# A change to a kernel

A Trainium2 kernel in raw Bass. Each change is traced through the code before it is run; then its result is given, and at the end why.

## The inputs

From the reference program:

~~~python
kernel_name = 'mk_adj_preln_d4_adj_r2_f03cf6'
~~~

The reference program's inputs, by name, type and shape:

~~~text
x: float32 [4096, 128]
adj: float32 [4096, 4096]
L0_gnn_W: float32 [128, 128]
L0_gnn_b: float32 [128]
L1_gnn_W: float32 [128, 128]
L1_gnn_b: float32 [128]
L2_gnn_weight: float32 [128, 128]
L2_gnn_a_l: float32 [128]
L2_gnn_a_r: float32 [128]
L2_gnn_b: float32 [128]
L3_gnn_gat_W: float32 [3, 128, 128]
L3_gnn_gat_a: float32 [3, 256, 1]
L3_gnn_edge_Wih: float32 [384, 128]
L3_gnn_edge_Whh: float32 [384, 128]
L3_gnn_edge_bih: float32 [384]
L3_gnn_edge_bhh: float32 [384]
L3_gnn_node_Wih: float32 [384, 128]
L3_gnn_node_Whh: float32 [384, 128]
L3_gnn_node_bih: float32 [384]
L3_gnn_node_bhh: float32 [384]
~~~

## The kernel

This version passes the check below. Parts that the changes do not touch are left out, as marked.

~~~python
from contextlib import ExitStack
import concourse.bass as bass
from concourse import mybir
from concourse.alu_op_type import AluOpType as ALU
ACT = mybir.ActivationFunctionType
AX = mybir.AxisListType
F32 = mybir.dt.float32
F32R = mybir.dt.float32r
BF16 = mybir.dt.bfloat16
I32 = mybir.dt.int32
FP8 = mybir.dt.float8e4
P = 128
N = 4096
T = N // P
W = 512
C = N // W
Q = W // P
G = T // Q
UNIT = Q * W
HEADS = 3
EPS = 1e-5
SLOPE = 0.2
LN2 = 0.6931471805599453
WINDOWS = P // (3 * HEADS)
STEP = 120.0
LIFT = 78.0
VCOLS = 3 * HEADS * WINDOWS
ECOLS = 3 * 2 * HEADS + 1
EPAD = 32
SCORES = 2 * HEADS
RING_EDGE = 6
RING_OUT = 4
MASKS = 4
MLOADS = 8
GROUPS = 5
AHEAD = 2
GBUFS = 3
WINDOW_MIN = 2.3e-19
ROUND = 12582912.0
LN_STEPS = {"deg": 5, "agg0": 6, "agg1": 6, "gat": 11}
LN_ROOT = {"deg": 3, "agg0": 4, "agg1": 4, "gat": 9}
GAT_TAKEN = 5
U_STEPS = 7
EDGE_STEPS = 4
NORM_STEPS, NORM_SUMS, NORM_EXP = 18, 3, 15
PREP_HEAD, PREP_SIGN = 9, 8
SLOW_STEPS = 2 * HEADS + 1
CELL_A, CELL_STEPS = 3, 6
def at(c, step, off, size):
    if isinstance(c, int):
        return slice(step * c + off, step * c + off + size)
    return bass.ds(c * step + off, size)
class Steps:
    def __init__(self, eng, sem, k, c):
        self.eng, self.sem, self.k, self.base, self.n = eng, sem, k, c * k, 0
    def inc(self, instruction):
        self.n += 1
        instruction.then_inc(self.sem, 1)
    def link(self, instruction):
        self.inc(instruction)
        self.eng.wait_ge(self.sem, self.base + self.n)
    def done(self):
        assert self.n == self.k, (self.sem, self.n)
def over_chunks(eng, body):
    body(0, True)
    with eng.Fori(1, C) as c:
        body(c, False)
def build(nc, x_d, rows_d, cols_d, diag_d, w_d, gru_d, col_d, row_d, masks_d, out_d):
    with ExitStack() as ctx:
        def sb(name, shape, dt=F32):
            return ctx.enter_context(nc.sbuf_tensor(name, shape, dt))
        def sem(name):
            return ctx.enter_context(nc.semaphore(name))
        def shared(name, shape, dt):
            with nc.sbuf_tensor(name, shape, dt) as view:
                return view
        bank = [ctx.enter_context(nc.psum_tensor(f"bank{i}", [P, W], F32)) for i in range(8)]
        a_lo = shared("a_lo", [P, G * UNIT], F32R)
        ring = sb("ring", [P, G * UNIT])
        x = sb("x", [P, N])
        s_hi = shared("s_hi", [P, N], F32R)
        reg1 = sb("reg1", [P, N])
        s_lo = shared("s_lo", [P, N], F32R)
        reg2 = sb("reg2", [P, N])
        reg3 = sb("reg3", [P, N + T])
        reg4 = sb("reg4", [P, N + W])
        a_hi = shared("a_hi", [P, 8192], F32R)
        work = sb("work", [P, 8192])
        outT = sb("outT", [P, W])
        hn = sb("hn", [P, W])
        hT = sb("hT", [P, W])
        wts = sb("wts", [P, 10 * P])
        gru = sb("gru", [P, 4 * 3 * P])
        cols = sb("cols", [P, 21])
        diag = sb("diag", [P, T])
        ident = sb("ident", [P, P])
        ident_r = sb("ident_r", [P, P], F32R)
        ones = sb("ones", [P, P])
        offdiag = sb("offdiag", [P, P])
        select = sb("select", [P, ECOLS])
        ne0 = sb("ne0", [P, T])
        pick = sb("pick", [SCORES, SCORES * P])
        b2all = sb("b2all", [P, P])
        wel = sb("wel", [P, P])
        wlr = sb("wlr", [P, 2])
        wa = sb("wa", [P, SCORES])
        gb = sb("gb", [P, 8])
        dinv0 = sb("dinv0", [P, T])
        dinv1 = sb("dinv1", [P, T])
        stats = sb("stats", [P, Q * 6])
        mv = sb("mv", [P, Q * 2])
        rstd = sb("rstd", [P, 3 * Q])
        bnst = sb("bnst", [P, C * 6])
        bnmv = sb("bnmv", [P, 6])
        elr = sb("elr", [P, 2 * T])
        el02 = sb("el02", [P, T])
        er02 = sb("er02", [P, T])
        er08 = sb("er08", [P, T])
        den = sb("den", [P, 4 * Q])
        esum = sb("esum", [P, Q * SCORES])
        e6 = sb("e6", [P, T * SCORES])
        d_e = sb("d_e", [P, T * HEADS])
        cnt = sb("cnt", [P, T])
        top = sb("top", [P, 20])
        flag = sb("flag", [1, 1], I32)
        c0 = sb("c0", [P, 3 * HEADS])
        wconst = sb("wconst", [P, 2 * WINDOWS])
        inv32 = sb("inv32", [P, 1])
        shift = sb("shift", [P, HEADS * WINDOWS])
        gd = sb("gd", [P, 7 * Q * HEADS])
        nr = sb("nr", [P, Q * SCORES])
        w0t, w1t, w2, w2t = (wts[:, i * P:(i + 1) * P] for i in range(4))
        gat_w = [wts[:, (4 + k) * P:(5 + k) * P] for k in range(HEADS)]
        gat_wt = [wts[:, (7 + k) * P:(8 + k) * P] for k in range(HEADS)]
        def gate_w(cell, hidden, gate):
            i = (2 * cell + hidden) * 3 + gate
            return gru[:, i * P:(i + 1) * P]
        rows = reg4[0:1, 0:2 * P]
        degp = reg4[:, 512:512 + 2 * T]
        deg = reg4[:, 1024:1024 + 7 * T]
        def gunit(g):
            b = g % GBUFS
            return work[:, b * UNIT:(b + 1) * UNIT]
        xw = reg3[:, :].rearrange("p (t f) -> p t f", f=P + 1)
        def gat_acc(c, i):
            b = (0, 5)[c % 2] + i // 2
            return bank[b][:, (i % 2) * 256:(i % 2) * 256 + P + 1]
        SP = 7168
        sp_all = work[:, SP:SP + T * EPAD // 2].bitcast(BF16)
        sm_all = work[:, SP + T * EPAD // 2:SP + T * EPAD].bitcast(BF16)
        ucut = work[:, 6144:6144 + 2 * Q * SCORES]
        def plus_minus(region, b):
            both = region[:, b * (UNIT // 2):(b + 1) * (UNIT // 2)]
            return both[:, 0:UNIT // 4].bitcast(FP8), both[:, UNIT // 4:UNIT // 2].bitcast(FP8), both.bitcast(FP8)
        made = [plus_minus(work, b) for b in range(MASKS)]
        sums_sb = work[:, 4096:4096 + W]
        temps = ring[:, RING_EDGE * UNIT:G * UNIT]
        e_temps = [temps[:, i * W:(i + 1) * W] for i in range(6)]
        kept = [plus_minus(ring[:, RING_OUT * UNIT:G * UNIT], b) for b in range(MLOADS)]
        VB = Q * HEADS * WINDOWS
        dsum, dok, dwin, dsel = (work[:, 4608 + i * VB:4608 + (i + 1) * VB] for i in range(4))
        VT = T * HEADS * WINDOWS
        vtmp = [work[:, i * VT:(i + 1) * VT] for i in range(3)]
        vp = reg3[:, 0:T * VCOLS // 2].bitcast(BF16)
        vm = reg3[:, N // 2:N // 2 + T * VCOLS // 2].bitcast(BF16)
        def tiles(t):
            b = t % GROUPS
            return work[:, b * HEADS * W:(b + 1) * HEADS * W]
        def guard(c, k):
            return reg3[:, ((c % 2) * HEADS + k) * W:((c % 2) * HEADS + k + 1) * W]
        nmask = reg3[:, 6 * W:7 * W]
        slow = reg3[:, 7 * W:8 * W]
        grows = reg4[0:SCORES, :]
        spare = ring[:, RING_OUT * UNIT:G * UNIT]
        rden = spare[:, 0:HEADS * W]
        nk = spare[:, 3 * W:6 * W]
        n_temps = [spare[:, (6 + i) * W:(7 + i) * W] for i in range(6)]
        res = spare[:, 12 * W:13 * W]
        s_passed = sem("waits_passed")
        s_const, s_xin = sem("constants_loaded"), sem("x_loaded")
        s_rows = [sem(f"row_tile_loaded{i}") for i in range(4)]
        s_unit = [sem(f"unit_loaded{i}") for i in range(G)]
        s_pc, s_dc, s_pw, s_dw = sem("pool_constants"), sem("dve_constants"), sem("weights_made"), sem("weights_kept")
        s_degd, s_dega, s_degs = sem("degree_half_dve"), sem("degree_half_act"), sem("degree_steps")
        s_degr = sem("degree_root")
        NODE = ("deg", "agg0", "agg1", "gat")
        s_ln, s_root, s_hturn, s_hT, s_proj, s_pkeep = (
            {p: sem(f"{p}_{what}") for p in NODE}
            for what in ("norm_steps", "norm_root", "h_turned", "hT_kept", "projected", "projection_kept"))
        s_pkeep_act = sem("agg1_projection_kept_act")
        s_scale = {p: sem(f"{p}_scale_steps") for p in ("agg0", "agg1")}
        s_bnstat = sem("bn_statistics")
        s_bn, s_bnroot, s_bnnorm, s_bnturn = sem("bn_steps"), sem("bn_root"), sem("bn_normalised"), sem("bn_turned")
        s_ahi, s_alo = ({p: sem(f"{p}_unit_{what}") for p in ("agg0", "agg1")} for what in ("high", "low"))
        PASSES = ("agg0", "agg1", "gat", "edge", "norm", "out")
        s_mm = {p: sem(f"{p}_unit_multiplied") for p in PASSES}
        s_sum, s_turn = ({p: sem(f"{p}_{what}") for p in ("agg0", "agg1", "edge", "norm")}
                         for what in ("sum_kept", "sum_turned"))
        s_e02 = sem("gat_exponentials")
        s_gmax, s_grelu, s_gexp, s_gy = sem("gat_max"), sem("gat_relu"), sem("gat_exp"), sem("gat_weights")
        s_gmm = s_mm["gat"]
        s_hkept = sem("gat_h_kept")
        s_fix = {p: sem(f"{p}_diagonal_cleared") for p in ("edge", "out")}
        s_mask = sem("edge_masks")
        s_stored = [sem(f"masks_stored{b}") for b in range(MASKS)]
        s_mload = [sem(f"masks_loaded{b}") for b in range(MLOADS)]
        s_ee, s_prep, s_ptop, s_vexp = sem("edge_steps"), sem("prep_steps"), sem("prep_top"), sem("prep_exp")
        s_flag = sem("flag_ready")
        s_ne, s_nexp, s_nturn, s_nrow = sem("norm_steps"), sem("norm_exp"), sem("norm_rows_turned"), sem("norm_rows_kept")
        s_relu, s_clamp, s_exp = sem("out_first_clamped"), sem("out_clamped"), sem("out_exp")
        s_y, s_used = sem("out_weights"), sem("out_tile_used")
        s_slow = sem("out_negative_steps")
        s_gg, s_ggk, s_rr, s_rrk = sem("guards_spread"), sem("guards_kept"), sem("dens_spread"), sem("dens_kept")
        s_nk, s_es = sem("out_sums_kept"), sem("edge_support")
        s_src, s_gm, s_ga, s_gv, s_ct, s_res = ({p: sem(f"{p}_{what}") for p in ("edge", "out")}
                                                for what in ("cell_source", "gates_multiplied", "gates_tanh",
                                                             "gates_steps", "cell_turned", "result"))
        s_store = sem("out_stored")
        def hold(eng):
            eng.sem_inc(s_passed, 1)
        SLOTS = {"agg0": G, "agg1": G, "gat": G, "edge": RING_EDGE, "out": RING_OUT}
        arrival, landed = {}, [0] * G
        for p in SLOTS:
            for n in range(C * G):
                landed[n % SLOTS[p]] += 16
                arrival[p, n] = landed[n % SLOTS[p]]
        def loaded(p, c, g):
            n = c * G + g
            return s_unit[n % SLOTS[p]], arrival[p, n]
        def ring_at(p, g, off=0, size=UNIT, c=0):
            slot = (c * G + g) % SLOTS[p]
            return slice(slot * UNIT + off, slot * UNIT + off + size)
        def unit_read(p, n):
            return (s_y, (n + 1) * Q) if p == "out" else (s_mm[p], n + 1)
        PARTS = ("edge", "out")
        GUARD_BANKS, DEN_BANKS = (4, 6, 7), (5, 6, 7)
# ... lines 237 to 251 left out
            def load(p, n):
                slot = n % SLOTS[p]
                if slot in user:
                    sp.wait_ge(*unit_read(*user[slot]))
                else:
                    sp.wait_ge(s_degd, T - 3 + slot // 2)
                    sp.wait_ge(s_dega, T - 3 + slot // 2)
                user[slot] = (p, n)
                sp.dma_start(ring[:, slot * UNIT:(slot + 1) * UNIT],
                             cols_d[n * P:(n + 1) * P, :]).then_inc(s_unit[slot], 16)
            def store_masks(n):
                sp.wait_ge(s_mask, n + 1)
                sp.dma_start(masks_d[n * P:(n + 1) * P, :], made[n % MASKS][2]).then_inc(s_stored[n % MASKS], 16)
            def load_masks(n):
                b = n % MLOADS
                if n >= MLOADS:
                    sp.wait_ge(s_mm["norm"], n - MLOADS + 1)
                elif b < MLOADS // 2:
                    sp.wait_ge(s_mm["edge"], C * G)
                else:
                    sp.wait_ge(s_ct["edge"], C)
                sp.dma_start(kept[b][2], masks_d[n * P:(n + 1) * P, :]).then_inc(s_mload[b], 16)
# ... lines 274 to 293 left out
        def _(pool):
            pool.memset(ident[:, :], 0.0).then_inc(s_pc, 1)
            pool.memset(ones[:, :], 1.0).then_inc(s_pc, 1)
            pool.memset(grows[:, N:N + W], 0.0).then_inc(s_pc, 1)
            pool.wait_ge(s_pc, 3)
            pool.affine_select(out=ident[:, :], in_=ident[:, :], compare_op=ALU.not_equal, fill=1.0,
                               base=0, pattern=[[-1, P]], channel_multiplier=1).then_inc(s_pc, 1)
        @block.scalar
        def _(act):
            def root(p, c):
                act.wait_ge(s_ln[p], c * LN_STEPS[p] + LN_ROOT[p])
                act.activation(rstd[:, Q:2 * Q], rstd[:, 0:Q], ACT.Sqrt).then_inc(s_root[p], 1)
            def keep_hT(p, c, first, func):
                act.wait_ge(s_hturn[p], c + 1)
                if not first:
                    act.wait_ge(s_proj[p], c)
                elif p != "deg":
                    act.wait_ge(s_proj[NODE[NODE.index(p) - 1]], C)
                act.activation(hT[:, :], bank[3][:, :], func).then_inc(s_hT[p], 1)
            def deg_body(c, first):
                for s in range(4):
                    act.wait_ge(s_rows[s], c * 16 + 16)
                    if s or not first:
                        act.wait_ge(s_dega, c * 4 + s)
                    act.activation(work[:, 0:N // 2], ring[:, s * N + N // 2:(s + 1) * N], ACT.Copy,
                                   accum_out=degp[:, at(c, 2 * Q, 2 * s + 1, 1)]).then_inc(s_dega, 1)
                    if s == 0:
                        root("deg", c)
                    if s == 2:
                        keep_hT("deg", c, first, ACT.Relu)
# ... lines 324 to 326 left out
            def project_keep(p, c):
                act.wait_ge(s_proj[p], c + 1)
                if p == "agg0":
                    act.activation(reg3[:, at(c, W, 0, W)], bank[4][:, :], ACT.Identity,
                                   bias=cols[:, 0:1]).then_inc(s_pkeep[p], 1)
                else:
                    act.activation(xw[:, at(c, Q, 0, Q), 0:P], bank[4][:, :].rearrange("p (q f) -> p q f", q=Q), ACT.Copy)
                    act.activation(reg4[:, at(c, W, 0, W)], bank[5][:, :], ACT.Copy,
                                   scale=1 - SLOPE).then_inc(s_pkeep_act, 1)
            for p in ("agg0", "agg1"):
                def finish_hT(p, c):
                    act.wait_ge(s_hturn[p], c)
                    act.wait_ge(s_proj["deg" if p == "agg0" else "agg0"], C)
                    act.wait_ge(s_proj[p], c - 1)
                    act.activation(hT[:, :], bank[3][:, :], ACT.Relu).then_inc(s_hT[p], 1)
                def keep_sum(p, c):
                    act.wait_ge(s_mm[p], c * G)
                    if c > 1:
                        act.wait_ge(s_turn[p], c - 1)
                    elif p == "agg1":
                        act.wait_ge(s_bnturn, C)
                    act.activation(outT[:, :], bank[(c - 1) % 2][:, :], ACT.Copy).then_inc(s_sum[p], 1)
# ... lines 349 to 384 left out
            def store_hT(c):
                act.wait_ge(s_hturn["gat"], c)
                act.activation(reg2[:, at(c, W, -W, W)], bank[3][:, :], ACT.Copy).then_inc(s_hT["gat"], 1)
            def keep_h(c):
                act.wait_ge(s_ln["gat"], c * LN_STEPS["gat"])
                act.activation(reg1[:, at(c, W, -W, W)], hn[:, :], ACT.Relu).then_inc(s_hkept, 1)
            for c in range(C):
                for g in range(G):
# ... lines 393 to 416 left out
            def keep_edge(c):
                act.wait_ge(s_mm["edge"], c * G)
                if c > 1:
                    act.wait_ge(s_turn["edge"], c - 1)
                else:
                    act.wait_ge(s_gy, G * C)
                act.activation(sums_sb, bank[(c - 1) % 2][:, :], ACT.Copy).then_inc(s_sum["edge"], 1)
                if c > 1:
                    act.wait_ge(s_gm["edge"], c - 1)
                act.activation(e_temps[0], bank[2 + (c - 1) % 2][:, :], ACT.Copy).then_inc(s_src["edge"], 1)
            def gates(p, c):
                gr, gz = (e_temps if p == "edge" else n_temps)[1:3]
                b = 4 * PARTS.index(p)
                act.wait_ge(s_gm[p], c)
                if c > 1:
                    act.wait_ge(s_gv[p], (c - 1) * CELL_STEPS)
                act.activation(gr, bank[5][:, :], ACT.Tanh, bias=gb[:, b:b + 1], scale=0.5)
                act.activation(gz, bank[6][:, :], ACT.Tanh, bias=gb[:, b + 1:b + 2], scale=0.5).then_inc(s_ga[p], 1)
            def candidate(p, c):
                gn, gt = (e_temps if p == "edge" else n_temps)[3:5]
                act.wait_ge(s_gv[p], (c - 1) * CELL_STEPS + CELL_A)
                act.activation(gn, gt, ACT.Tanh).then_inc(s_ga[p], 1)
            for c in range(1, C):
                keep_edge(c)
                gates("edge", c)
                candidate("edge", c)
            keep_edge(C)
            act.wait_ge(s_prep, PREP_HEAD + 2)
            act.activation(vtmp[1], vtmp[1], ACT.Exp).then_inc(s_vexp, 1)
            gates("edge", C)
            act.wait_ge(s_prep, PREP_HEAD + PREP_SIGN + 2)
            act.activation(vtmp[1], vtmp[1], ACT.Exp).then_inc(s_vexp, 1)
            candidate("edge", C)
            def keep_norm(c):
                act.wait_ge(s_mm["norm"], c * G)
                if c > 1:
                    act.wait_ge(s_turn["norm"], c - 1)
                act.activation(outT[0:VCOLS, :], bank[(c - 1) % 2][0:VCOLS, :], ACT.Copy).then_inc(s_sum["norm"], 1)
            def guards(c):
                act.wait_ge(s_ne, (c - 1) * NORM_STEPS + NORM_EXP)
                act.activation(gd[:, 5 * Q * HEADS:6 * Q * HEADS], gd[:, 4 * Q * HEADS:5 * Q * HEADS],
                               ACT.Exp).then_inc(s_nexp, 1)
            def guard_rows(c):
                act.wait_ge(s_nturn, c)
                act.activation(grows[:, at(c, W, -W, W)], bank[3 if c < C else 0][0:SCORES, :], ACT.Copy).then_inc(s_nrow, 1)
            for c in range(1, C):
                keep_norm(c)
                guards(c)
                guard_rows(c)
            keep_norm(C)
            def keep_guards(c):
                act.wait_ge(s_gg, c + 1)
                if c == 0:
                    act.wait_ge(s_mm["norm"], G * C)
                if c > 1:
                    act.wait_ge(s_clamp, (c - 1) * T)
                    act.wait_ge(s_relu, (c - 1) * T)
                for k in range(HEADS):
                    last = act.activation(guard(c, k), bank[GUARD_BANKS[k]][:, :], ACT.Copy)
                last.then_inc(s_ggk, 1)
            def keep_dens(c):
                act.wait_ge(s_rr, c + 1)
                if c:
                    act.wait_ge(s_nk, HEADS * c)
                for k in range(HEADS):
                    last = act.activation(rden[:, k * W:(k + 1) * W], bank[DEN_BANKS[k]][:, :], ACT.Copy)
                last.then_inc(s_rrk, 1)
            def keep_edge_support(c):
                act.wait_ge(s_es, c)
                if c > 1:
                    act.wait_ge(s_gm["out"], c - 1)
                act.activation(n_temps[0], bank[0][:, :], ACT.Copy, scale=1.0 / HEADS).then_inc(s_src["out"], 1)
            def store(c):
                act.wait_ge(s_res["out"], c)
                act.dma_start(out_d.rearrange("(t p) f -> p t f", p=P)[:, at(c, Q, -Q, Q), :],
                              res.rearrange("p (t f) -> p t f", f=P)).then_inc(s_store, 16)
            def first_clamp(n):
                c, t = n // T, n % T
                if t == 0:
                    act.wait_ge(s_ggk, c + 1)
                if n >= GROUPS:
                    act.wait_ge(s_used, n + 1 - GROUPS)
                act.activation(tiles(n)[:, 0:W], guard(c, 0), ACT.Relu, bias=ne0[:, t:t + 1]).then_inc(s_relu, 1)
            keep_guards(0)
            first_clamp(0)
            for c in range(C):
                for t in range(T):
                    n = c * T + t
                    if c == 0 and t == 6:
                        guards(C)
                    if c == 0 and t == 8:
                        guard_rows(C)
                    if t == 10 and c + 1 < C:
                        keep_guards(c + 1)
                    if c and t == 8:
                        keep_edge_support(c)
                    if c and t == 17:
                        gates("out", c)
                    if c and t == 20:
                        candidate("out", c)
                    if c and t == 28:
                        store(c)
                    if t == 30:
                        keep_dens(c)
                    if n + 1 < C * T:
                        first_clamp(n + 1)
                    act.wait_ge(s_clamp, n + 1)
                    act.wait_ge(s_relu, n + 1)
                    act.activation(tiles(n), tiles(n), ACT.Exp, scale=-1.0).then_inc(s_exp, 1)
            keep_edge_support(C)
            gates("out", C)
            candidate("out", C)
            store(C)
            act.wait_ge(s_store, 16 * C)
        @block.vector
        def _(dve):
            def spread(ap, n, axis=2):
                shape = [P, ap.shape[1]]
                shape.insert(axis, n)
                return ap.unsqueeze(axis).to_broadcast(shape)
            s = Steps(dve, s_dc, 2, 0)
            dve.memset(inv32[:, :], 1.0 / 32)
            for b in range(WINDOWS):
                dve.memset(wconst[:, b:b + 1], STEP * b + LIFT)
                dve.memset(wconst[:, WINDOWS + b:WINDOWS + b + 1], float(WINDOWS - b))
            dve.wait_ge(s_pc, 4)
            dve.tensor_scalar(offdiag[:, :], ident[:, :], -1.0, 1.0, ALU.mult, ALU.add)
            dve.tensor_copy(ident_r[:, :], ident[:, :])
            s.inc(dve.tensor_copy(pick[:, :].rearrange("p (r m) -> p r m", r=SCORES),
                                  ident[0:SCORES, 0:SCORES].unsqueeze(2).to_broadcast([SCORES, SCORES, P])))
            dve.tensor_reduce(select[:, :], ident[:, :].rearrange("p (q m) -> p m q", q=Q)[:, 0:ECOLS, :],
                              AX.X, ALU.add)
            dve.wait_ge(s_const, 16 * 5)
            for cell in range(2):
                bi, bh = 9 + 6 * cell, 12 + 6 * cell
                dve.tensor_tensor(gb[:, 4 * cell:4 * cell + 2], cols[:, bi:bi + 2], cols[:, bh:bh + 2], ALU.add)
                dve.tensor_copy(gb[:, 4 * cell + 2:4 * cell + 3], cols[:, bi + 2:bi + 3])
                last = dve.tensor_copy(gb[:, 4 * cell + 3:4 * cell + 4], cols[:, bh + 2:bh + 3])
            s.link(last)
            s.done()
            gb_v = gb[:, :].rearrange("p (c g) -> p c g", g=4)[:, :, 0:2]
            s = Steps(dve, s_dw, 2, 0)
            s.inc(dve.tensor_scalar(gb_v, gb_v, 0.5, None, ALU.mult))
            dve.wait_ge(s_pw, 1)
            dve.tensor_copy(wlr[:, :], bank[7][:, 0:2])
            dve.tensor_copy(wel[:, :], bank[7][:, 0:1].to_broadcast([P, P]))
            dve.tensor_copy(wa[:, :].rearrange("p (h k) -> p h k", h=2),
                            bank[7][:, 2:2 + SCORES].rearrange("p (k h) -> p h k", h=2))
            s.inc(dve.tensor_copy(b2all[:, :], bank[6][:, 0:P]))
            s.done()
            def per_tile(ap):
                return ap.rearrange("p (q f) -> p q f", q=Q)
            def norm_in(s, c):
                for q in range(Q):
                    last = dve.bn_stats(stats[:, q * 6:(q + 1) * 6], x[:, at(c, W, q * P, P)])
                s.link(last)
                hold(dve)
                for q in range(Q):
                    last = dve.bn_aggr(mv[:, q * 2:(q + 1) * 2], stats[:, q * 6:(q + 1) * 6])
                s.link(last)
                s.inc(dve.tensor_scalar(rstd[:, 0:Q], mv[:, 1:2 * Q:2], EPS, None, ALU.add))
            def norm_out(s, p, c, cc):
                dve.wait_ge(s_root[p], cc)
                s.link(dve.reciprocal(rstd[:, 2 * Q:3 * Q], rstd[:, Q:2 * Q]))
                for q in range(Q):
                    last = dve.tensor_scalar(hn[:, q * P:(q + 1) * P], x[:, at(c, W, q * P, P)],
                                             mv[:, 2 * q:2 * q + 1], rstd[:, 2 * Q + q:2 * Q + q + 1],
                                             ALU.subtract, ALU.mult)
                return last
            dve.wait_ge(s_xin, 16)
# ... lines 587 to 615 left out
            def scale(p, g):
# ... lines 617 to 620 left out
                else:
                    dve.wait_ge(s_bnturn, g + 1)
                    src = bank[2][:, :]
                s.link(dve.tensor_tensor(per_tile(hn[:, :]), per_tile(src), spread(dinv, P), ALU.mult))
                s.link(dve.tensor_copy(s_hi[:, g * W:(g + 1) * W], hn[:, :]))
                s.link(dve.tensor_tensor(s_lo[:, g * W:(g + 1) * W], hn[:, :],
                                        s_hi[:, g * W:(g + 1) * W].bitcast(F32), ALU.subtract))
                s.done()
            def bn_norm(g):
                if g:
                    dve.wait_ge(s_bnturn, g)
                dve.tensor_scalar(outT[:, :], reg3[:, g * W:(g + 1) * W], bnmv[:, 0:1], bnmv[:, 5:6],
                                  ALU.subtract, ALU.mult).then_inc(s_bnnorm, 1)
            def agg_nodes_in(p, c, s):
                dinv = dinv0 if p == "agg0" else dinv1
                dve.wait_ge(s_turn[p], c)
                for q in range(Q):
                    xq = x[:, at(c, W, q * P - W, P)]
                    last = dve.scalar_tensor_tensor(xq, bank[2][:, q * P:(q + 1) * P], dinv[:, at(c, Q, q - Q, 1)],
                                                    xq, ALU.mult, ALU.add)
                s.link(last)
                norm_in(s, c - 1)
            def agg_project(p, c):
                if p == "agg0":
                    dve.wait_ge(s_pkeep[p], c)
                    dve.bn_stats(bnst[:, at(c, 6, -6, 6)], reg3[:, at(c, W, -W, W)]).then_inc(s_bnstat, 1)
                else:
                    dve.wait_ge(s_proj[p], c)
                    dve.tensor_copy(elr[:, at(c, 2 * Q, -2 * Q, 2 * Q)], bank[6][:, 0:2 * Q]).then_inc(s_pkeep[p], 1)
# ... lines 650 to 714 left out
            def gat_nodes_out(c, s):
                dve.wait_ge(s_hkept, c - 1)
                s.inc(norm_out(s, "gat", c - 1, c))
                s.done()
            def gat_project(c):
                s = Steps(dve, s_pkeep["gat"], U_STEPS, c - 1)
                HS = Q * SCORES
# ... lines 722 to 738 left out
            def gat_max(n):
                c, g = n // G, n % G
                if n >= GBUFS:
                    dve.wait_ge(s_gy, n - GBUFS + 1)
                for q in (0, 1):
                    m = g * Q + q
                    last = dve.tensor_scalar(gunit(n)[:, q * W:(q + 1) * W], reg4[:, at(c, W, 0, W)],
                                             elr[:, 2 * m + 1:2 * m + 2], er02[:, m:m + 1], ALU.add, ALU.max)
                last.then_inc(s_gmax, 1)
# ... lines 748 to 769 left out
            def clear_diagonal(p, g):
                for q in range(Q):
                    z = ring[:, ring_at(p, g, q * W + q * P, P, c=g)]
                    last = dve.tensor_tensor(z, z, offdiag[:, :], ALU.mult)
                last.then_inc(s_fix[p], 1)
                dve.wait_ge(s_fix[p], g + 1)
# ... lines 776 to 800 left out
            def cell_in(p, c, s):
                gr, gt = (e_temps if p == "edge" else n_temps)[1:5:3]
                b = 4 * PARTS.index(p)
                dve.wait_ge(s_ga[p], c * 2 - 1)
                s.link(dve.tensor_scalar(gr, gr, 0.5, 0.5, ALU.mult, ALU.add))
                s.link(dve.scalar_tensor_tensor(gt, bank[7][:, :], gb[:, b + 3:b + 4], gr, ALU.add, ALU.mult))
                s.inc(dve.scalar_tensor_tensor(gt, bank[4][:, :], gb[:, b + 2:b + 3], gt, ALU.add, ALU.add))
            def cell_end(p, c, s):
                gr, gz, gn, gt, cells = (e_temps if p == "edge" else n_temps)[1:6]
                dve.wait_ge(s_ga[p], c * 2)
                s.link(dve.tensor_tensor(gr, reg2[:, at(c, W, -W, W)], gn, ALU.subtract))
                s.link(dve.scalar_tensor_tensor(gr, gz, 1.0, gr, ALU.add, ALU.mult))
                if c > 1:
                    dve.wait_ge(s_ct[p], c - 1)
                s.inc(dve.scalar_tensor_tensor(cells, gr, 0.5, gn, ALU.mult, ALU.add))
                s.done()
            def result(p, c):
                dve.wait_ge(s_ct[p], c)
                if p == "out" and c > 1:
                    dve.wait_ge(s_store, (c - 1) * 16)
                for q in range(Q):
                    xq = x[:, at(c, W, q * P - W, P)]
                    dst = xq if p == "edge" else res[:, q * P:(q + 1) * P]
                    last = dve.scalar_tensor_tensor(dst, bank[5][:, q * P:(q + 1) * P],
                                                    diag[:, at(c, Q, q - Q, 1)], xq, ALU.mult, ALU.add)
                last.then_inc(s_res[p], 1)
# ... lines 827 to 869 left out
            KW = HEADS * WINDOWS
# ... lines 871 to 893 left out
            def norm_nodes_in(c, s):
                def g_at(i):
                    return gd[:, i * Q * HEADS:(i + 1) * Q * HEADS]
                def win(a):
                    return a.rearrange("p (n b) -> p n b", b=WINDOWS)
                dve.wait_ge(s_turn["norm"], c)
                vv = bank[2 if c < C else 0][:, 0:Q * VCOLS].rearrange("p (t v) -> p t v", v=VCOLS)
                dv = dsum.rearrange("p (t v) -> p t v", v=KW)
                s.link(dve.tensor_copy(dv, vv[:, :, 2 * KW:3 * KW]))
                s.link(dve.tensor_tensor(dv, dv, vv[:, :, KW:2 * KW], ALU.add))
                s.link(dve.tensor_tensor(dv, dv, vv[:, :, 0:KW], ALU.add))
                s.link(dve.tensor_scalar(dok, dsum, WINDOW_MIN, None, ALU.is_ge))
                s.link(dve.tensor_tensor(win(dwin), win(dok), spread(wconst[:, WINDOWS:2 * WINDOWS], Q * HEADS, 1), ALU.mult))
                s.link(dve.tensor_reduce(g_at(0), win(dwin), AX.X, ALU.max))
                s.link(dve.tensor_tensor(win(dsel), win(dwin), spread(g_at(0), WINDOWS), ALU.is_equal))
                s.link(dve.tensor_tensor(dsel, dsel, dok, ALU.mult))
                s.link(dve.tensor_tensor(dsel, dsel, dsum, ALU.mult))
                s.link(dve.tensor_reduce(g_at(1), win(dsel), AX.X, ALU.add))
                s.link(dve.tensor_scalar(g_at(2), g_at(0), STEP, None, ALU.mult))
                g2 = g_at(2).rearrange("p (t k) -> p t k", k=HEADS)
                s.link(dve.tensor_tensor(g2, g2, spread(c0[:, 2 * HEADS:3 * HEADS], Q, 1), ALU.add))
                s.link(dve.tensor_scalar(g_at(3), g_at(1).bitcast(I32), LN2 / 2 ** 23, 0.1 - 127 * LN2,
                                         ALU.mult, ALU.add))
                s.link(dve.tensor_tensor(g_at(6), g_at(2), g_at(3), ALU.add))
                s.inc(dve.tensor_tensor(g_at(4), g_at(2), g_at(6), ALU.subtract))
            def norm_nodes_out(c, s):
                def g_at(i):
                    return gd[:, i * Q * HEADS:(i + 1) * Q * HEADS]
                dve.wait_ge(s_nexp, c)
                s.link(dve.tensor_tensor(g_at(0), g_at(1), g_at(5), ALU.mult))
                s.link(dve.tensor_scalar(g_at(0), g_at(0), 1.0e-30, None, ALU.max))
                if c > 1:
                    dve.wait_ge(s_nturn, c - 1)
                nv = nr[:, :].rearrange("p (t e) -> p t e", e=SCORES)
                dve.tensor_copy(nv[:, :, 0:HEADS], g_at(6).rearrange("p (t k) -> p t k", k=HEADS))
                s.inc(dve.reciprocal(nv[:, :, HEADS:SCORES], g_at(0).rearrange("p (t k) -> p t k", k=HEADS)))
                s.done()
            for c in range(1, C):
                s = Steps(dve, s_ne, NORM_STEPS, c - 1)
                norm_nodes_in(c, s)
                if c == 1:
                    result("edge", C)
                norm_nodes_out(c, s)
            negative = dve.value_load(flag[0:1, 0:1], min_val=0, max_val=1)
            def take_chunk(c):
                dve.wait_ge(s_used, c * T)
                dve.wait_ge(s_rrk, c)
                if c > 1:
                    dve.wait_ge(s_es, c - 1)
                for k in range(HEADS):
                    dve.tensor_tensor(nk[:, k * W:(k + 1) * W], bank[1 + k][:, :],
                                      rden[:, k * W:(k + 1) * W], ALU.mult).then_inc(s_nk, 1)
            def clamps(n, negatives):
                c, t = n // T, n % T
                if t == 0:
                    dve.wait_ge(s_ggk, c + 1)
                if n >= GROUPS:
                    dve.wait_ge(s_used, n + 1 - GROUPS)
                s = Steps(dve, s_slow, SLOW_STEPS, n)
                if negatives:
                    dve.wait_ge(*loaded("out", c, t // Q))
                    if n:
                        dve.wait_ge(s_clamp, n)
                    dve.wait_ge(s_relu, n + 1)
                    s.link(dve.tensor_scalar(nmask, ring[:, ring_at("out", t // Q, (t % Q) * W, W)],
                                             0.0, None, ALU.is_lt))
                for k in range(0 if negatives else 1, HEADS):
                    arg = guard(c, k)
                    if negatives:
                        s.link(dve.scalar_tensor_tensor(slow, nmask, d_e[:, t * HEADS + k:t * HEADS + k + 1],
                                                        arg, ALU.mult, ALU.add))
                        arg = slow
                    last = dve.tensor_scalar(tiles(n)[:, k * W:(k + 1) * W], arg,
                                             e6[:, t * SCORES + k:t * SCORES + k + 1], 0.0, ALU.subtract, ALU.max)
                    if negatives and k < HEADS - 1:
                        s.link(last)
                last.then_inc(s_clamp, 1)
            def out_pass(negatives):
                for n in range(AHEAD):
                    clamps(n, negatives)
                for c in range(C):
                    s = Steps(dve, s_gv["out"], CELL_STEPS, c - 1)
                    for t in range(T):
                        n = c * T + t
                        if n + AHEAD < C * T:
                            clamps(n + AHEAD, negatives)
                        g, q = t // Q, t % Q
                        if q == 0:
                            dve.wait_ge(*loaded("out", c, g))
                            if c == g:
                                clear_diagonal("out", g)
                        dve.wait_ge(s_exp, n + 1)
                        tv = tiles(n).rearrange("p (k i) -> p k i", k=HEADS)
                        dve.tensor_tensor(tv, tv, spread(ring[:, ring_at("out", g, q * W, W)], HEADS, 1),
                                          ALU.mult).then_inc(s_y, 1)
                        if c == 0 and t == 3:
                            sn = Steps(dve, s_ne, NORM_STEPS, C - 1)
                            norm_nodes_in(C, sn)
                        if c == 0 and t == 6:
                            norm_nodes_out(C, sn)
                        if c:
                            if t == 2:
                                take_chunk(c)
                            if t == 18:
                                cell_in("out", c, s)
                            if t == 21:
                                cell_end("out", c, s)
                            if t == 27:
                                result("out", c)
            with dve.If(negative == 0):
                out_pass(False)
            with dve.Else():
                out_pass(True)
            take_chunk(C)
            s = Steps(dve, s_gv["out"], CELL_STEPS, C - 1)
            cell_in("out", C, s)
            cell_end("out", C, s)
            result("out", C)
        @block.tensor
        def _(pe):
            def turn(dst, src, m=P):
                for q in range(Q):
                    last = pe.transpose(dst[:, q * m:(q + 1) * m], src[0:m, q * P:(q + 1) * P], ident[0:m, 0:m])
                return last
            pe.wait_ge(s_const, 16 * 5)
            pe.wait_ge(s_pc, 4)
            pe.matmul(bank[6][:, 0:P], ones[0:1, :], rows[0:1, P:2 * P], start=True, stop=True)
            pe.matmul(bank[7][:, 0:2], w2t, cols[:, 1:3], start=True, stop=True)
            for k in range(HEADS):
                last = pe.matmul(bank[7][:, 2 + 2 * k:4 + 2 * k], gat_wt[k], cols[:, 3 + 2 * k:5 + 2 * k],
                                 start=True, stop=True)
            last.then_inc(s_pw, 1)
            def turn_h(p, c):
                pe.wait_ge(s_ln[p], c * LN_STEPS[p])
                if not (isinstance(c, int) and c == 1):
                    pe.wait_ge(s_hT[p], c - 1)
                elif p != "deg":
                    pe.wait_ge(s_hT[NODE[NODE.index(p) - 1]], C)
                src = hn
                if p == "gat":
                    pe.wait_ge(s_hkept, c)
                    src = reg1[:, at(c, W, -W, W)]
                turn(bank[3], src).then_inc(s_hturn[p], 1)
            def project(p, c):
                pe.wait_ge(s_hT[p], c)
                if p == "deg":
                    if not (isinstance(c, int) and c == 1):
                        pe.wait_ge(s_pkeep[p], c - 1)
                    for q in range(Q):
                        o = bank[4][:, q * P:(q + 1) * P]
                        pe.matmul(o, ones[0:1, :], rows[0:1, 0:P], start=True, stop=False)
                        last = pe.matmul(o, hT[:, q * P:(q + 1) * P], w0t, start=False, stop=True)
                elif p == "agg0":
                    pe.wait_ge(s_pkeep["deg"], C)
                    pe.wait_ge(s_pkeep[p], c - 1)
                    last = pe.matmul(bank[4][:, :], w1t, hT[:, :], start=True, stop=True)
                elif p == "agg1":
                    pe.wait_ge(s_pkeep["agg0"], C)
                    pe.wait_ge(s_dw, 2)
                    pe.wait_ge(s_pkeep[p], c - 1)
                    pe.wait_ge(s_pkeep_act, c - 1)
                    pe.matmul(bank[5][:, :], wel[:, :], hT[:, :], start=True, stop=True)
                    for q in range(Q):
                        pe.matmul(bank[6][:, 2 * q:2 * q + 2], hT[:, q * P:(q + 1) * P], wlr[:, :],
                                  start=True, stop=True)
                    for q in range(Q):
                        last = pe.matmul(bank[4][:, q * P:(q + 1) * P], hT[:, q * P:(q + 1) * P], w2,
                                         start=True, stop=True)
                else:
                    pe.wait_ge(s_pkeep_act, C)
                    pe.wait_ge(s_pkeep[p], (c - 1) * U_STEPS)
                    for q in range(Q):
                        last = pe.matmul(bank[4][:, q * SCORES:(q + 1) * SCORES], reg2[:, at(c, W, q * P - W, P)],
                                         wa[:, :], start=True, stop=True)
                last.then_inc(s_proj[p], 1)
            def deg_body(c, first):
                turn_h("deg", c + 1)
                project("deg", c + 1)
            pe.wait_ge(s_ln["deg"], LN_STEPS["deg"])
            turn(bank[3], hn).then_inc(s_hturn["deg"], 1)
            project("deg", 1)
            with pe.Fori(2, C + 1) as c:
                turn_h("deg", c)
                project("deg", c)
            def turn_sum(p, c, m=P):
                pe.wait_ge(s_sum[p], c)
                if p == "norm":
                    if c > 1:
                        pe.wait_ge(s_ne, (c - 2) * NORM_STEPS + NORM_SUMS)
                else:
                    pe.wait_ge(s_ln[p], (c - 1) * LN_STEPS[p])
                hold(pe)
                turn(bank[0 if p == "norm" and c == C else 2], outT, m).then_inc(s_turn[p], 1)
            def own_rows(acc, c):
                for q in range(Q):
                    t = c * Q + q
                    o = acc[:, q * P:(q + 1) * P]
                    pe.matmul(o, s_hi[:, t * P:(t + 1) * P], ident_r[:, :], start=False, stop=False)
                    pe.matmul(o, s_lo[:, t * P:(t + 1) * P], ident_r[:, :], start=False, stop=False)
            for p in ("agg0", "agg1"):
                def turn_bn(g):
                    pe.wait_ge(s_bnnorm, g + 1)
                    if g:
                        pe.wait_ge(s_scale["agg1"], 3 * (g - 1) + 1)
                    else:
                        pe.wait_ge(s_ln["agg0"], C * LN_STEPS["agg0"])
                    turn(bank[2], outT).then_inc(s_bnturn, 1)
# ... lines 1101 to 1182 left out
            def turn_edge(c):
                pe.wait_ge(s_sum["edge"], c)
                if c > 1:
                    pe.wait_ge(s_gv["edge"], (c - 2) * CELL_STEPS + CELL_A)
                for q in range(Q):
                    last = pe.matmul(bank[4][:, q * ECOLS:(q + 1) * ECOLS], sums_sb[:, q * P:(q + 1) * P],
                                     select[:, :], start=q == 0, stop=q == Q - 1)
                last.then_inc(s_turn["edge"], 1)
            def gates(p, c):
                pe.wait_ge(s_src[p], c)
                if c > 1:
                    pe.wait_ge(s_res[p], c - 1)
                if p == "edge":
                    pe.wait_ge(s_ee, c * EDGE_STEPS)
                src, h, cell = (e_temps if p == "edge" else n_temps)[0], reg2[:, at(c, W, -W, W)], PARTS.index(p)
                for gate, b in ((0, 5), (1, 6)):
                    pe.matmul(bank[b][:, :], gate_w(cell, 0, gate), src, start=True, stop=False)
                    pe.matmul(bank[b][:, :], gate_w(cell, 1, gate), h, start=False, stop=True)
                pe.matmul(bank[7][:, :], gate_w(cell, 1, 2), h, start=True, stop=True)
                pe.matmul(bank[4][:, :], gate_w(cell, 0, 2), src, start=True, stop=True).then_inc(s_gm[p], 1)
            def turn_cells(p, c):
                pe.wait_ge(s_gv[p], c * CELL_STEPS)
                turn(bank[5], (e_temps if p == "edge" else n_temps)[5]).then_inc(s_ct[p], 1)
# ... lines 1206 to 1224 left out
            def turn_rows(c):
                pe.wait_ge(s_ne, c * NORM_STEPS)
                if c > 1:
                    pe.wait_ge(s_nrow, c - 1)
                for q in range(Q):
                    last = pe.transpose(bank[3 if c < C else 0][0:SCORES, q * P:(q + 1) * P],
                                        nr[:, q * SCORES:(q + 1) * SCORES], ident[:, :])
                last.then_inc(s_nturn, 1)
# ... lines 1233 to 1236 left out
                    pe.wait_ge(s_sum["edge"], C)
                for g in range(G):
                    n = c * G + g
                    pe.wait_ge(s_mload[n % MLOADS], 16 * (n // MLOADS + 1))
                    for q in range(Q):
                        t = g * Q + q
                        for table, mask in ((vp, kept[n % MLOADS][0]), (vm, kept[n % MLOADS][1])):
                            last = pe.matmul(bank[c % 2][0:VCOLS, :], table[:, t * VCOLS:(t + 1) * VCOLS],
                                             mask[:, q * W:(q + 1) * W], start=t == 0 and table is vp,
                                             stop=t == T - 1 and table is vm)
                    last.then_inc(s_mm["norm"], 1)
                    if c == 0 and g == 3:
                        turn_cells("edge", C)
                    if c and g == 0:
                        turn_sum("norm", c, VCOLS)
                    if c and g == 6:
                        turn_rows(c)
            def spread_rows(c, first_row, banks):
                for k in range(HEADS):
                    r = first_row + k
                    last = pe.matmul(bank[banks[k]][:, :], pick[:, r * P:(r + 1) * P], grows[:, at(c, W, 0, W)],
                                     start=True, stop=True)
                return last
            def heads(c):
                pe.wait_ge(s_nk, HEADS * c)
                if c > 1:
                    pe.wait_ge(s_src["out"], c - 1)
                else:
                    pe.wait_ge(s_sum["norm"], C)
                for k in range(HEADS):
                    last = pe.matmul(bank[0][:, :], gat_w[k], nk[:, k * W:(k + 1) * W],
                                     start=(k == 0), stop=(k == HEADS - 1))
                last.then_inc(s_es, 1)
            def spread_dens(c):
                if c:
                    pe.wait_ge(s_res["out"], c)
                else:
                    pe.wait_ge(s_res["edge"], C)
                    pe.wait_ge(s_ggk, 2)
                spread_rows(c, HEADS, DEN_BANKS).then_inc(s_rr, 1)
            def spread_guards(c):
                if c == 0:
                    pe.wait_ge(s_gv["edge"], (C - 1) * CELL_STEPS + CELL_A)
                elif c == 1:
                    pe.wait_ge(s_ggk, 1)
                else:
                    pe.wait_ge(s_rrk, c - 1)
                pe.wait_ge(s_nrow, c + 1)
                spread_rows(c, 0, GUARD_BANKS).then_inc(s_gg, 1)
            spread_guards(0)
            for c in range(C):
                for g in range(G):
                    for q in range(Q):
                        t = g * Q + q
                        h = reg1[:, t * P:(t + 1) * P]
                        for k in range(HEADS):
                            if t == 0 and c:
                                pe.wait_ge(s_nk, HEADS * (c - 1) + k + 1)
                            if t == 0 and c == 0 and k == 0:
                                pe.wait_ge(s_sum["norm"], C)
                                pe.wait_ge(s_ne, (C - 2) * NORM_STEPS + NORM_SUMS)
                                pe.wait_ge(s_nrow, C - 1)
                            if k == 0:
                                pe.wait_ge(s_y, c * T + (t + 1))
                            last = pe.matmul(bank[1 + k][:, :], h, tiles(c * T + t)[:, k * W:(k + 1) * W],
                                             start=t == 0, stop=t == T - 1)
                        last.then_inc(s_used, 1)
                    if c == 0 and g == 0:
                        turn_sum("norm", C, VCOLS)
                    if c == 0 and g == 1:
                        turn_rows(C)
                    if c and g == 0:
                        heads(c)
                    if g == 1 and c + 1 < C:
                        spread_guards(c + 1)
                    if c and g == 2:
                        if c + 1 < C:
                            pe.wait_ge(s_ggk, c + 2)
                        gates("out", c)
                    if c and g == 5:
                        turn_cells("out", c)
                    if g == 6:
                        spread_dens(c)
            heads(C)
            gates("out", C)
            turn_cells("out", C)
def kernel(x, adj, L0_gnn_W, L0_gnn_b, L1_gnn_W, L1_gnn_b, L2_gnn_weight, L2_gnn_a_l, L2_gnn_a_r, L2_gnn_b,
           L3_gnn_gat_W, L3_gnn_gat_a, L3_gnn_edge_Wih, L3_gnn_edge_Whh, L3_gnn_edge_bih, L3_gnn_edge_bhh,
           L3_gnn_node_Wih, L3_gnn_node_Whh, L3_gnn_node_bih, L3_gnn_node_bhh):
    import numpy as np
    import concourse.bacc as bacc
    from concourse.bass_utils import run_bass_kernel_spmd
    x, adj = np.asarray(x), np.asarray(adj)
    gat_w, gat_a = np.asarray(L3_gnn_gat_W), np.asarray(L3_gnn_gat_a)
    def turned(a):
        return np.asarray(a).T
    units = adj.T.reshape(G, Q, P, C, W).transpose(3, 0, 2, 1, 4).reshape(C * G * P, UNIT)
    weights = np.concatenate(
        [turned(L0_gnn_W), turned(L1_gnn_W), np.asarray(L2_gnn_weight), turned(L2_gnn_weight)]
        + [gat_w[k] for k in range(HEADS)] + [gat_w[k].T for k in range(HEADS)], axis=1)
    cells = np.concatenate([turned(w) for w in (L3_gnn_edge_Wih, L3_gnn_edge_Whh, L3_gnn_node_Wih,
                                                L3_gnn_node_Whh)], axis=1)
    columns = np.stack(
        [np.asarray(a) for a in (L1_gnn_b, L2_gnn_a_l, L2_gnn_a_r)]
        + [gat_a[k, h * P:(h + 1) * P, 0] for k in range(HEADS) for h in range(2)]
        + [np.asarray(b)[g * P:(g + 1) * P] for b in (L3_gnn_edge_bih, L3_gnn_edge_bhh, L3_gnn_node_bih,
                                                      L3_gnn_node_bhh) for g in range(3)], axis=1)
    row_pair = np.concatenate([np.asarray(L0_gnn_b), np.asarray(L2_gnn_b)])[None, :]
    arrays = {
        "in_x": x,
        "in_adj_rows": adj,
        "in_adj_units": units,
        "in_adj_diag": np.diagonal(adj).reshape(T, P).T,
        "in_weights": weights,
        "in_cells": cells,
        "in_columns": columns,
        "in_rows": row_pair,
    }
    arrays = {name: np.ascontiguousarray(a) for name, a in arrays.items()}
    nc = bacc.Bacc("TRN2", target_bir_lowering=False, num_devices=1)
    args = [nc.dram_tensor(name, a.shape, F32, kind="ExternalInput").ap() for name, a in arrays.items()]
    masks = nc.dram_tensor("masks", (C * G * P, 2 * UNIT), FP8, kind="Internal").ap()
    out = nc.dram_tensor("out", (N, P), F32, kind="ExternalOutput").ap()
    build(nc, *args, masks, out)
    return run_bass_kernel_spmd(nc, [arrays], core_ids=[0]).results[0]["out"]
~~~

## The check

Each version is built for the chip and then run in the instruction-level simulator with its race detector on. The run must end, and the outputs must be finite and agree with the reference within bounds. A version can fail by a data race, a semaphore race, a deadlock, NaN or inf, wrong values, a read of memory that it has not written, or a refusal by the build. The simulator fills memory that was never written with NaN and refuses most reads of bytes that still belong to an earlier tile. The race detector takes semaphore waits and drains, with what follows from them, as order. Queue order serves between TensorE's matmuls and transposes, except in the row-tile case below; on another engine it does not order a compute instruction's write after an earlier compute instruction's read, whatever the distance. It also counts as data races, when nothing orders them, two engines on one PSUM bank and 32-partition quadrant, reads included; two matmuls from different row tiles of one tiling mode into one bank and quadrant; and two Pool instructions in which different Q7 cores both read or both write the same 16 partitions, the cores being counted from each operand's start partition. A wait on an engine's compute instruction covers its earlier compute instructions. Most reads of SBUF or PSUM bytes last written under another tensor's name are refused, padding included.

## Change 1, to the kernel above

~~~diff
--- before.py
+++ after.py
@@ -44,7 +44,7 @@
 EDGE_STEPS = 4
 NORM_STEPS, NORM_SUMS, NORM_EXP = 18, 3, 15
 PREP_HEAD, PREP_SIGN = 9, 8
-SLOW_STEPS = 2 * HEADS + 1
+SLOW_STEPS = 2 * HEADS
 CELL_A, CELL_STEPS = 3, 6
 def at(c, step, off, size):
     if isinstance(c, int):
@@ -502,9 +502,9 @@
             for c in range(C):
                 for t in range(T):
                     n = c * T + t
-                    if c == 0 and t == 6:
+                    if c == 0 and t == 10:
                         guards(C)
-                    if c == 0 and t == 8:
+                    if c == 0 and t == 20:
                         guard_rows(C)
                     if t == 10 and c + 1 < C:
                         keep_guards(c + 1)
@@ -514,7 +514,7 @@
                         gates("out", c)
                     if c and t == 20:
                         candidate("out", c)
-                    if c and t == 28:
+                    if c and t == 29:
                         store(c)
                     if t == 30:
                         keep_dens(c)
@@ -986,10 +986,10 @@
                         tv = tiles(n).rearrange("p (k i) -> p k i", k=HEADS)
                         dve.tensor_tensor(tv, tv, spread(ring[:, ring_at("out", g, q * W, W)], HEADS, 1),
                                           ALU.mult).then_inc(s_y, 1)
-                        if c == 0 and t == 3:
+                        if c == 0 and t == 6:
                             sn = Steps(dve, s_ne, NORM_STEPS, C - 1)
                             norm_nodes_in(C, sn)
-                        if c == 0 and t == 6:
+                        if c == 0 and t == 10:
                             norm_nodes_out(C, sn)
                         if c:
                             if t == 2:
@@ -998,7 +998,7 @@
                                 cell_in("out", c, s)
                             if t == 21:
                                 cell_end("out", c, s)
-                            if t == 27:
+                            if t == 25:
                                 result("out", c)
             with dve.If(negative == 0):
                 out_pass(False)
@@ -1303,7 +1303,7 @@
                         last.then_inc(s_used, 1)
                     if c == 0 and g == 0:
                         turn_sum("norm", C, VCOLS)
-                    if c == 0 and g == 1:
+                    if c == 0 and g == 3:
                         turn_rows(C)
                     if c and g == 0:
                         heads(c)
~~~

### Trace

1. The hunks, in order.
 a. `SLOW_STEPS` goes from 7 to 6. It is the base multiplier of `s_slow` in `clamps`.
 b. ACT, c == 0: `guards(C)` moves from t 6 to 10 (`s_ne`, `s_nexp`, `gd`). `guard_rows(C)` moves from t 8 to 20 (`s_nturn`, bank 0, `grows`, `s_nrow`).
 c. ACT: `store(c)` moves from t 28 to 29 (`s_res`, `s_store`, `res`).
 d. DVE, c == 0: `norm_nodes_in(C)` moves from t 3 to 6 (bank 0, `dsum`, `dok`, `dwin`, `dsel`, `gd`). `norm_nodes_out(C)` moves from t 6 to 10 (`gd`, `nr`).
 e. DVE: `result("out", c)` moves from t 27 to 25 (bank 5, `res`).
 f. PE, c == 0: `turn_rows(C)` moves from g 1 to 3 (bank 0, `nr`, `s_nturn`).

2. Hunk a. In `clamps(n, True)` the increments of `s_slow` are: `nmask` 1, `slow` once per head 3, and `if negatives and k < HEADS - 1: s.link(last)` 2, so 6. The last head's clamp increments `s_clamp` instead. With base 6n, n = 0 ends at 6 and n = 1 first waits for 7, which is reached. With the old 7, n = 1 would wait for 8 while the semaphore stood at 7, so the old constant suits only a run where the flag is 0. No `done()` is called here. The new count equals the real one, and the other branch never uses it.

3. Hunks b, d, f: can the new places deadlock? ACT at t 10 waits `s_ne >= 7*18+15 = 141`. DVE supplies it at t 6, after the product of n = 6, which needs `s_exp >= 7`; ACT issued exp(6) earlier. `norm_nodes_in` waits `s_turn["norm"] >= 8`, given by `turn_sum("norm", C, VCOLS)` after g 0, which needs `s_used` work of t 0..3 only. DVE at t 10 waits `s_exp >= 11`, and ACT's exp(10) follows `guards(C)` and `keep_guards(1)`; the latter needs PE's `spread_guards(1)` at g 1, whose `s_nrow >= 2` is long met. `norm_nodes_out(C)` then takes `s_nexp >= 8` and brings `s_ne` to 144. PE `turn_rows(C)` after t 15 waits 144, and ACT t 20 waits `s_nturn >= 8`. Every chain runs forward.

4. Bank 0 after the later `guard_rows(C)`. `heads(1)` writes bank 0 and does not name `s_nrow` 8. It waits `s_nk >= 3`, which comes from `take_chunk(1)` after `s_rrk >= 1`, which ACT posts in `keep_dens(0)` at t 30, after t 20 on the same engine. A wait on an engine's compute instruction covers its earlier compute instructions, so this read is ordered. `grows` chunk 7 is first spread at c = 6, with `s_nrow >= 8` waited.

5. Hunk d: where do the scratch buffers lie? `VB = Q * HEADS * WINDOWS` = 4*3*14 = 168. `dsum`, `dok`, `dwin`, `dsel` are `work[:, 4608 + i * VB ...]`: 4608–4776, 4776–4944, 4944–5112, 5112–5280. The tiles are `work[:, b * HEADS * W:(b + 1) * HEADS * W]`, with b = n % 5, 1536 columns each. Tile slot 3 is 4608–6144, holding n = 3, 8, 13. The scratch therefore sits inside slot 3. Is slot 3 idle while `norm_nodes_in(C)` runs?

6. The old place, for comparison. At t 3 DVE waited `s_turn["norm"] >= 8`, which PE posts after its matmuls of t 3, so n = 3 was already consumed. The next user is n = 8: DVE `clamps(8)` is issued at t 6 (AHEAD = 2), after the scratch use in queue order. ACT `first_clamp(8)` is issued in iteration n = 7, after `guards(C)` at t 6 had waited for `s_ne` 141. By the links, steps 1 to 14 of `norm_nodes_in`, with all scratch accesses among them, precede that value. Slot 3 was lent exactly between n = 3 and n = 8.

7. The new place. DVE t = 6 begins with `clamps(n + AHEAD, negatives)`, so `clamps(8)` writes slot 3 columns 5120–6144 first, with `s_used >= 4`. Then comes the product of n = 6, then `norm_nodes_in(C)`, whose `tensor_copy(dv, ...)` writes 4608–4776 and whose `dsel` steps write up to 5280. Tile 8 is being filled at that moment.
 ACT, iteration n = 7: `first_clamp(8)` waits `s_used >= 4` and writes `tiles(8)[:, 0:W]` = 4608–5120. `guards(C)`, the only ACT wait on `s_ne` here, is now at t 10, behind it. ACT iteration 8 then waits `s_clamp >= 9`, posted by `clamps(8)` before the scratch writes, and `s_relu >= 9`, and runs Exp over 4608–6144.

8. Does any wait order these? On the DVE side, before `norm_nodes_in` the highest waits are `s_exp >= 7` (exp(6), issued before `first_clamp(8)`) and `s_turn["norm"] >= 8` from PE, which depends on PE's t 0..3 and on `s_sum`, not on `s_relu` 9. The links inside it wait on DVE's own `s_ne`. On the ACT side, `first_clamp(8)` needs `s_used >= 4`, and exp(8) needs `s_clamp >= 9`; neither implies any step of `norm_nodes_in`. So ACT writes 4608–5120 and DVE writes and reads the same columns with nothing between them. The overlap is at the same partitions. The Trainium skill's picture page states that engines run in parallel unless a semaphore lies between them.

9. The consequence in values as well: whichever writes last, either the sums of chunk 8 (`dsum`, `dok`) are replaced by clamp or exp results, or tile 8's first head and columns 5120–5280 of its second hold scratch numbers. These would be wrong values, but the unordered accesses exist on every schedule and come first.

10. Hunks c and e. `result("out", c)` at t 25 waits `s_ct["out"] >= c`; PE posts it after g 5, which needs products through t 23, already issued. `cell_end` at t 21 supplies `s_gv`. `res` is guarded by `s_store >= (c-1)*16`, and `store(c)` at t 29 waits `s_res`. `spread_dens(c)` at g 6 waits `s_res` c, posted during t 25, before products 26 and 27 are issued and without need of them. No cycle appears.

11. Weighing. The step constant, the later guard rows, the store and the earlier result all close. The moved `norm_nodes_in(C)` uses scratch in tile slot 3 after that slot has been handed to n = 8, against `first_clamp(8)` and exp(8) on ACT, with no wait between. The forecast is a data race on `work` columns 4608–5280; wrong numbers would follow behind it.

Verdict before the run: it fails with a data race (chance of passing: 3 in 100).

### Result

The version failed with a data race.

~~~text
RaceCondition: Single-core race (core 0)
WRITE(work) without proper synchronization with prior op WRITE(work) which is Activation instruction #680, but this WRITE is only synchronized with Activation instructions through #679.
Prior Instruction I-2427 : ACT Activation wait:S[out_tile_used]>=4 out=[dt.float32@work_set+4608:[[8192, 128], [1, 512]]] in=[dt.float32@reg3_set:[[4128, 128], [1, 512]], dt.float32@ne0_set+8:[[32, 128], [1, 1]], 1, 0] func=ActivationFunctionType.Relu  update:S[out_first_clamped]++1
Current Instruction I-6677 : DVE TensorCopy wait:S[norm_sum_turned]>=8 out=[dt.float32@work_set+4608:[[8192, 128], [1, 168]]] in=[dt.float32@bank0_set+84:[[512, 128], [126, 4], [1, 42]]]  update:S[norm_steps]++1
~~~

## Trying a fix

Step 7 found this: the I-6677 `tensor_copy(dv, ...)` meets `first_clamp(8)`, I-2427, at `work` column 4608. The repair needs the scratch finished before `s_clamp` 7, which ACT already waits for. At t 3 it precedes `clamps(6)`; t 4 would not.

~~~diff
--- before.py
+++ after.py
@@ -987,5 +987,5 @@
                         dve.tensor_tensor(tv, tv, spread(ring[:, ring_at("out", g, q * W, W)], HEADS, 1),
                                           ALU.mult).then_inc(s_y, 1)
-                        if c == 0 and t == 6:
+                        if c == 0 and t == 3:
                             sn = Steps(dve, s_ne, NORM_STEPS, C - 1)
                             norm_nodes_in(C, sn)
~~~

DVE finishes the scratch at t 3, then issues `clamps(6)` at t 4. ACT waits `s_clamp >= 7` for exp(6) before it issues `first_clamp(8)`, so the late `guards(C)` is not needed as a fence. `s_turn["norm"] >= 8` still frees slot 3. No count changes. The remaining risk is a hidden fault in the late `turn_rows(C)`, `guard_rows(C)` or the moved result; their waits appear closed, so a pass is likely. Chance of passing: 91 in 100.

The patched version passed the check.

The pass bears out the cause in the branch simulated; the other branch was likely not run, and the patched version was not run on a chip. The patch cures the fault and gives up the later `norm_nodes_in(C, sn)`, one move of hunk d. By the code, DVE t 5 with `guards(C)` at ACT t 7 would keep part of that delay (not run), so a repair does not need `s_clamp` 7 as its fence; only the one tried does. No other hunk was tested alone.

## Why change 1 failed

A borrowed slot must be given back before its next owner writes it on any engine. In the passing kernel two waits saw to that: `guards(C)` waited for `s_ne` 141, and exp(6) for `s_clamp` 7, posted by `clamps(6)` behind the scratch work. The change lost both. The rule comes from the message and the Trainium skill's picture page; a chip could corrupt tile 8 or chunk 8's sums (not run).

The trace in hindsight. The forecast was right, and steps 7 and 8 decided it. Step 7's "writes slot 3 columns 5120–6144 first" is false under `out_pass(True)`, where `range(0 if negatives else 1, HEADS)` makes it 4608–6144. Step 8's list of the highest waits before `norm_nodes_in`, and its "nothing between them" for `first_clamp(8)`, are likewise false there: `clamps(8, True)` waits `s_relu >= 9`, so only exp(8) stays unordered. Step 11's "no wait between" for `first_clamp(8)` is false there for the same reason. The reported stop at #679 fits the other branch. The counts 6, 141, 144 and 168 recount correctly. Step 6 names one fence of the old place, `guards(C)`; the wait of exp(6) for `s_clamp >= 7` was a second, and the patched version rests on it. Its pass also fits the closures of steps 4 and 10 and of the parts of step 3 that it keeps, within what was run; the `out_pass(True)` count of step 2 is likely not run.

To carry over. When work that borrows a slot of a rotating buffer is moved, or a wait that fences it is moved, recompute which trip next owns that slot, and check that each of that trip's writers is still ordered after the borrower's last access, directly or through other waits.
